# A change to a kernel

A Trainium2 kernel in Tile for eight cores. Each change is traced through the code before it is run; then its result is given, and at the end why.

## The inputs

From the reference program:

~~~python
kernel_name = 'mk_conv_preact_d1_conv_nchw8_9882b9'
_drawn_inputs = setup_float32
def setup_float32(seed: int = 0):
    np.random.seed(seed)
    _w = jnp.asarray
    def _rec_inputs():
        import jax
        import jax.numpy as jnp
        _gk = jax.random.key(0)
        x = -0.000125 + 0.9999 * jax.random.normal(jax.random.fold_in(_gk, 1), (32, 8, 256, 512), jnp.float32)
        return x
    x = _rec_inputs()
    def _L0_conv_setup():
        import jax, jax.numpy as jnp
        import numpy as np
        T, B, N, D = (32, 8, 256, 512)
        TAU = 2.0
        VTH = 1.0
        ALPHA = 4.0
        def _spike(v):
            s = jax.nn.sigmoid(ALPHA * v)
            return s + jax.lax.stop_gradient((v > 0).astype(v.dtype) - s)
        key = jax.random.key(0)
        k0, k1, k2 = jax.random.split(key, 3)
        scale = 1.0 / np.sqrt(D)
        return {'x': jax.random.normal(k0, (T, B, N, D), jnp.float32), 'tr_mx': jnp.zeros((B, N, D), jnp.float32), 'W_lif': jax.random.normal(k1, (D, D), jnp.float32) * scale, 'b_lif': jnp.zeros((D,), jnp.float32), 'W_rec': jax.random.normal(k2, (D, D), jnp.float32) * scale, 'b_rec': jnp.zeros((D,), jnp.float32)}
    _L0_conv_all = _L0_conv_setup()
    _L0_conv_in = {k: v for k, v in _L0_conv_all.items() if k in ('tr_mx', 'W_lif', 'b_lif', 'W_rec', 'b_rec', )}
    del _L0_conv_all
    return {
        "x": x,
        "L0_conv_tr_mx": _L0_conv_in["tr_mx"],
        "L0_conv_W_lif": _L0_conv_in["W_lif"],
        "L0_conv_b_lif": _L0_conv_in["b_lif"],
        "L0_conv_W_rec": _L0_conv_in["W_rec"],
        "L0_conv_b_rec": _L0_conv_in["b_rec"],
    }
def setup_float32(seed=0):
    import zlib
    import numpy as np
    out = dict(_drawn_inputs(seed))
    spreads = {'L0_conv_tr_mx': (0.0, 0.587), 'L0_conv_b_lif': (0.0, 0.1), 'L0_conv_b_rec': (0.0, 0.1)}
    factors = {}
    for name, (base, spread) in spreads.items():
        noise = np.random.default_rng([zlib.crc32(name.encode()), seed]).standard_normal(out[name].shape)
        drawn = base * np.exp(spread * noise) if base else spread * noise
        out[name] = jnp.asarray(drawn.astype(out[name].dtype))
    for name, factor in factors.items():
        out[name] = (out[name] * factor).astype(out[name].dtype)
    return out
def setup_inputs():
    return {k: jnp.asarray(v).astype(jnp.bfloat16) for k, v in setup_float32(0).items()}
~~~

## The kernel

This version passes the check below.

~~~python
import ml_dtypes
import numpy as np
from concourse import bass, mybir
from concourse.libnrt import (
    PhysicalAddress,
    get_dma_mask_from_physical,
    logical_to_physical_core_id,
)
A = mybir.AluOpType
AF = mybir.ActivationFunctionType
ET = mybir.EngineType
BF = mybir.dt.bfloat16
F32 = mybir.dt.float32
T, B, N, D = 32, 8, 256, 512
NARM = 256
RING = 5
EARLY = 12
CHUNK = 4
BATCHES = [1, 1, 1, 1, 2, 2, 2, 2, 4, 8, 8]
LOCAL = 4
SUMMED = 6
def input_shard_spec():
    return {
        "x": (None, ("core_a", "core_b"), None, None),
        "L0_conv_tr_mx": (("core_a", "core_b", "hbm"), None, None),
    }
def _consts():
    c = np.zeros((128, 40), np.float32)
    c[:, 0:32] = 2.0 ** np.arange(32)[None, :]
    c[:, 32] = 1.0
    c[65, 33] = -1.0
    return c
def _constb():
    c = np.zeros((128, 384), np.float32)
    c[:, 0:128] = np.eye(128)
    c[:, [128 + 64, 128 + 65, 128 + 96]] = -1.0
    c[:, [256 + 0, 256 + 32]] = 1.0
    return c.astype(ml_dtypes.bfloat16)
def _sel():
    s = np.zeros((8, 8, 128), np.float32)
    for r in range(8):
        s[r, 2 * (r // 2) : 2 * (r // 2) + 2, :] = 1.0 / (2 * N * D)
    return s.reshape(64, 128)
def kernel(tc, ins, outs):
    nc = tc.nc
    x, out = ins["x"], outs[0]
    consts = nc.inline_tensor(_consts(), name="gn_consts")
    constb = nc.inline_tensor(_constb(), name="gn_constb")
    seld = nc.inline_tensor(_sel(), name="gn_sel")
    pid = nc.sync.partition_id()
    own = pid % 2
    batch_of, starts = {}, []
    t0 = 0
    for j, n in enumerate(BATCHES):
        starts.append(t0)
        for t in range(t0, t0 + n):
            batch_of[t] = j
        t0 += n
    with (
        tc.tile_pool(name="const", bufs=1) as cp,
        tc.tile_pool(name="work", bufs=2) as wp,
        tc.tile_pool(name="pst", bufs=1, space=bass.MemoryType.PSUM) as pst,
        tc.tile_pool(name="ps1", bufs=2, space=bass.MemoryType.PSUM) as ps1,
        tc.tile_pool(name="ps2", bufs=2, space=bass.MemoryType.PSUM) as ps2,
        tc.tile_pool(name="pss", bufs=1, space=bass.MemoryType.PSUM) as pss,
    ):
        ring = [cp.tile([128, 8, 2 * D], BF, name=f"ring{i}") for i in range(RING)]
        recvs = {j: cp.tile([8, 2 * n], F32, name=f"recv{j}") for j, n in enumerate(BATCHES) if starts[j] >= LOCAL}
        xs, xo = {}, {}
        cst = cp.tile([128, 40], F32, name="cst")
        onesn = cp.tile([128, 128], F32, name="onesn")
        half = cp.tile([128, 32], F32, name="half")
        cbf = cp.tile([128, 384], BF, name="cbf")
        sel = cp.tile([8, 128], F32, name="sel")
        wl = cp.tile([128, 4, D], BF, name="wl")
        wr = cp.tile([128, 4, D], BF, name="wr")
        bl = cp.tile([1, D], BF, name="bl")
        br = cp.tile([128, 2, D], BF, name="br")
        lst = cp.tile([128, D], BF, name="lst")
        warm = cp.tile([128, 512], BF, name="warm")
        ident = cbf[:, 0:128]
        for t in range(T):
            xs[t] = cp.tile([128, 2 * D], BF, name=f"x{t}")
        chunks = [list(range(t, min(T, t + CHUNK))) for t in range(EARLY, T, CHUNK)]
        def load_x(t):
            src = x[t, bass.ds(own, 1)].rearrange("o (p q) d -> p (o q d)", q=2)
            nc.sync.dma_start(out=xs[t][:], in_=src)
        def load_other(t):
            src = x[t, bass.ds(1 - own, 1)].rearrange("o (p q) d -> p (o q d)", q=2)
            xo[t] = wp.tile([128, 2 * D], BF, name=f"xo{t}", tag="xo", bufs=4)
            nc.sync.dma_start(out=xo[t][:], in_=src)
        with (
            tc.collective(
                replica_groups=[list(range(8))],
                shared_outs=[r[:] for r in ring] + [r[:] for r in recvs.values()] + [xs[t][:] for t in range(EARLY, T)],
                sems=len(BATCHES) + 2 * RING + 1 + len(chunks),
            ) as cc,
            tc.manual_schedule(),
        ):
            st_sems = cc.sems[: len(BATCHES)]
            arr_sems = cc.sems[len(BATCHES) : len(BATCHES) + RING]
            credits = cc.sems[len(BATCHES) + RING : len(BATCHES) + 2 * RING]
            told = cc.sems[len(BATCHES) + 2 * RING]
            fed = cc.sems[len(BATCHES) + 2 * RING + 1 :]
            parts = {}
            negm, rstd, rs2, R = {}, {}, {}, {}
            def part(j, o=""):
                if (j, o) not in parts:
                    parts[j, o] = cp.tile([128, 2 * BATCHES[j]], F32, name=f"part{o}{j}")
                return parts[j, o]
            def add_up(t, src, o="", on_dve=False):
                j = batch_of[t]
                i = t - starts[j]
                p = part(j, o)[:, i : i + 1]
                if on_dve:
                    jd = wp.tile([128, 2 * D], BF, name="jd", bufs=1)
                    nc.vector.tensor_scalar(jd[:], src[:], 1.0, 0.0, op0=A.mult, op1=A.add, accum_out=p)
                else:
                    ja = wp.tile([128, 2 * D], BF, name="ja", bufs=1)
                    nc.scalar.activation(ja[:], src[:], AF.Identity, accum_out=p)
            def square_up(t, src, o=""):
                j = batch_of[t]
                n, i = BATCHES[j], t - starts[j]
                ja = wp.tile([128, 2 * D], BF, name="ja", bufs=1)
                nc.scalar.activation(ja[:], src[:], AF.Square, accum_out=part(j, o)[:, n + i : n + i + 1])
            def stats_send(j):
                n = BATCHES[j]
                loc = pss.tile([1, 2 * n], F32, name="loc", tag="st")
                nc.tensor.matmul(loc[:], cst[:, 32:33], part(j)[:], start=True, stop=True)
                mine = cp.tile([1, 2 * n], F32, name=f"mine{j}")
                nc.scalar.copy(mine[:], loc[:])
                inc = cc.remote_dma_broadcast_einops(
                    recvs[j][:], mine[:], remote_sem=st_sems[j], repeat="R p f -> S (R p) f"
                )
                cc.wait_inc(st_sems[j], inc, acquire=[recvs[j][:]])
            def stats_finish(j):
                n, s0 = BATCHES[j], starts[j]
                tot = pss.tile([128, 2 * n], F32, name="tot", tag="st")
                if s0 < LOCAL:
                    nc.tensor.matmul(tot[:], onesn[:], part(j)[:], start=True, stop=False)
                    nc.tensor.matmul(tot[:], onesn[:], part(j, "o")[:], start=False, stop=True)
                else:
                    nc.tensor.matmul(tot[:], sel[:], recvs[j][:], start=True, stop=True)
                ms = cp.tile([128, 2 * n], F32, name=f"ms{j}")
                m, e2 = ms[:, 0:n], ms[:, n : 2 * n]
                nm = cp.tile([128, n], F32, name=f"nm{j}")
                ve = cp.tile([128, n], F32, name=f"ve{j}")
                rd = cp.tile([128, n], F32, name=f"rd{j}")
                r2 = cp.tile([128, n], F32, name=f"r2{j}")
                sd = cp.tile([128, n], F32, name=f"sd{j}")
                rr = cp.tile([128, n], BF, name=f"rr{j}")
                for i in range(n):
                    t = s0 + i
                    negm[t] = nm[:, i : i + 1]
                    rstd[t] = rd[:, i : i + 1]
                    rs2[t] = r2[:, i : i + 1]
                    R[t] = rr[:, i : i + 1]
                nc.vector.tensor_copy(ms[:], tot[:])
                yield
                nc.vector.scalar_tensor_tensor(ve[:], m, -1.0, m, op0=A.mult, op1=A.mult)
                nc.vector.tensor_scalar(nm[:], m, -1.0, None, op0=A.mult)
                yield
                nc.vector.tensor_tensor(ve[:], ve[:], e2, op=A.add)
                nc.vector.tensor_copy(rr[64:128, :], ms[64:128, 0:n])
                yield
                nc.vector.tensor_scalar(ve[:], ve[:], 0.0, 1e-5, op0=A.max, op1=A.add)
                nc.vector.tensor_tensor(rr[96:128, :], ms[96:128, 0:n], rr[96:128, :], op=A.subtract)
                nc.gpsimd.tensor_tensor(rd[:], ve[:], half[:, 0:n], op=A.pow)
                yield
                nc.vector.tensor_tensor(sd[:], ve[:], rd[:], op=A.mult)
                nc.vector.tensor_tensor(r2[:], rd[:], cst[:, s0 : s0 + n], op=A.mult)
                yield
                nc.vector.tensor_copy(rr[0:64, :], sd[0:64, :])
                yield
                nc.vector.tensor_tensor(rr[32:64, :], sd[32:64, :], rr[32:64, :], op=A.subtract)
            pending = []
            def small(k=1):
                for _ in range(k):
                    while pending:
                        try:
                            next(pending[0])
                            break
                        except StopIteration:
                            pending.pop(0)
            xT, xm, p1, g = {}, {}, {}, {}
            state = {}
            def transposed(src):
                pt = pst.tile([128, 4, 256], BF, name="pt")
                for k in range(4):
                    for q in range(2):
                        nc.tensor.transpose(
                            pt[:, k, q * 128 : (q + 1) * 128], src[:, q * D + k * 128 : q * D + (k + 1) * 128], ident
                        )
                return pt
            def first(t):
                pt = transposed(xs[t])
                xT[t] = wp.tile([128, 4, 256], BF, name="xT", bufs=5)
                if t == 0:
                    nc.vector.tensor_scalar(
                        xT[t][:], pt[:], 1.0, 0.0, op0=A.mult, op1=A.add, accum_out=part(0)[:, 0:1]
                    )
                elif t < SUMMED:
                    i = t - starts[batch_of[t]]
                    nc.scalar.activation(
                        xT[t][:], pt[:], AF.Identity, accum_out=part(batch_of[t])[:, i : i + 1]
                    )
                else:
                    nc.scalar.activation(xT[t][:], pt[:], AF.Copy)
            def center(t):
                xm[t] = wp.tile([128, 4, 256], BF, name="xm")
                nc.scalar.activation(xm[t][:], xT[t][:], AF.Identity, bias=negm[t])
            def shifted(t):
                nc.gpsimd.tensor_tensor(xs[t][:], xs[t][:], br[:].rearrange("p q d -> p (q d)"), op=A.add)
            def product_raw(t, part=range(4)):
                if t not in p1:
                    p1[t] = ps1.tile([128, 4, 256], F32, name="p1")
                for e in part:
                    for k in range(4):
                        nc.tensor.matmul(
                            p1[t][:, e, :],
                            wl[:, k, e * 128 : (e + 1) * 128],
                            xT[t][:, k, :],
                            start=(k == 0 and e % 2 == 0),
                            stop=False,
                        )
            def product_bias(t):
                for e in range(4):
                    nc.tensor.matmul(
                        p1[t][:, e, :],
                        lst[:, e * 128 : (e + 1) * 128],
                        R[t].broadcast_to([128, 256]),
                        start=False,
                        stop=(e % 2 == 1),
                    )
            def charge(t):
                Y = wp.tile([128, 4, 256], F32, name="Y", bufs=1)
                nc.vector.scalar_tensor_tensor(Y[:], p1[t][:], rs2[t], state["u"][:], op0=A.mult, op1=A.add)
                state["Y"] = Y
            def gate(t):
                g[t] = wp.tile([128, 4, 256], BF, name="g")
                nc.vector.scalar_tensor_tensor(
                    g[t][:], state["Y"][:], float(2.0 ** (t + 1)), xm[t][:], op0=A.is_le, op1=A.mult
                )
            def reset(t):
                u = wp.tile([128, 4, 256], F32, name="u")
                nc.vector.scalar_tensor_tensor(
                    u[:], state["Y"][:], float(2.0 ** (t + 1)), state["Y"][:], op0=A.is_le, op1=A.mult
                )
                state["u"] = u
            p2s = {}
            def second(t):
                for q in range(2):
                    p2 = ps2.tile([128, D], F32, name="p2")
                    for k in range(4):
                        nc.tensor.matmul(
                            p2[:], g[t][:, k, q * 128 : (q + 1) * 128], wr[:, k, :], start=(k == 0), stop=(k == 3)
                        )
                    p2s[t, q] = p2
            def final(t, q):
                nc.vector.scalar_tensor_tensor(
                    ring[t % RING][:, 0, q * D : (q + 1) * D],
                    p2s.pop((t, q))[:],
                    rstd[t],
                    xs[t][:, q * D : (q + 1) * D],
                    op0=A.mult,
                    op1=A.add,
                )
            def phys(lg, r, par):
                return PhysicalAddress.from_phys(logical_to_physical_core_id(lg - lg % 8 + r, par, trn_type="TRN2"))
            def engines_for(me, peers):
                masks = {i: get_dma_mask_from_physical(me.phys, peers[i].phys) for i in range(1, 8)}
                engs = {}
                for i in sorted(masks, key=lambda i: bin(masks[i]).count("1")):
                    engs[i] = next(e for e in range(16) if masks[i] >> e & 1 and e not in engs.values())
                return engs
            feeds = {2 * c + 2: c for c in range(len(chunks))}
            def ship(t):
                s, nxt = t % RING, (t + 1) % RING
                slot = ring[s]
                for arm in tc.SwitchCoreId([ET.Pool], n=NARM):
                    lg, par = arm.logical, arm.node_id_4 & 1
                    r = lg % 8
                    peers = [phys(lg, i, par) for i in range(8)]
                    c = feeds.get(t)
                    if c is not None and r == 1:
                        mask = get_dma_mask_from_physical(arm.pa.phys, peers[0].phys)
                        for i in chunks[c]:
                            cc.remote_dma(
                                xs[i][:],
                                xo[i][:],
                                remote_sem=fed[c],
                                pid=peers[0].pnc,
                                routing_id=peers[0].rid,
                                dma_engine_mask=mask,
                            )
                    if c is not None and r == 0:
                        mask = get_dma_mask_from_physical(peers[1].phys, arm.pa.phys)
                        cc.wait_inc(
                            fed[c], len(chunks[c]) * bin(mask).count("1"), acquire=[xs[i][:] for i in chunks[c]]
                        )
                    if r != 0:
                        mask = get_dma_mask_from_physical(arm.pa.phys, peers[0].phys)
                        if t >= RING:
                            cc.wait_inc(credits[s], 1, block_collective=True)
                        cc.remote_dma(
                            slot[:, r, :],
                            slot[:, 0, :],
                            remote_sem=arr_sems[s],
                            pid=peers[0].pnc,
                            routing_id=peers[0].rid,
                            dma_engine_mask=mask,
                        )
                    else:
                        if t == 0:
                            cc.wait_entry_barrier(synchronizes=[slot[:]])
                        if RING <= t + 1 < T:
                            engs = engines_for(arm.pa, peers)
                            cc.remote_sem_update(
                                credits[nxt],
                                pid=peers[1].pnc,
                                routing_id=peers[1].rid,
                                dma_engine_mask=1 << engs[1],
                                release=[ring[nxt][:]],
                                local_sem=told,
                            )
                            cc.remote_dma_fused(
                                [
                                    bass.RemoteDMATransfer(
                                        dma_engine_mask=1 << engs[i],
                                        srcs=[],
                                        dsts=[
                                            bass.Dst(None, rid=peers[i].rid, pnc=peers[i].pnc, write_sem=credits[nxt].sem)
                                        ],
                                        alu_op=bass.HOSTGEN_ALU_COPY,
                                    )
                                    for i in range(2, 8)
                                ],
                                local_sem=told,
                            )
                        if t == T - 1:
                            cc.wait_inc(told, 7 * (T - RING), block_collective=True)
                        tot = sum(bin(get_dma_mask_from_physical(p.phys, peers[0].phys)).count("1") for p in peers[1:])
                        cc.wait_inc(arr_sems[s], tot, acquire=[slot[:]])
            def store(t):
                with tc.If(pid == 0):
                    nc.sync.dma_start(out=out[t].rearrange("b (p q) d -> p b (q d)", q=2), in_=ring[t % RING][:])
            nc.vector.memset(warm[:], 0.0)
            nc.vector.memset(onesn[:], 1.0 / (2 * N * D))
            nc.vector.memset(half[:], -0.5)
            wact = cp.tile([128, 8], F32, name="wact")
            nc.vector.memset(wact[:], 0.0)
            mem = cp.tile([128, 2 * D], BF, name="mem")
            nc.scalar.dma_start(out=cbf[:], in_=constb[:, :])
            nc.scalar.dma_start(out=wl[:], in_=ins["L0_conv_W_lif"][:, :].rearrange("(k p) e -> p k e", p=128))
            nc.scalar.dma_start(out=bl[:], in_=ins["L0_conv_b_lif"][:].rearrange("(o d) -> o d", o=1))
            nc.scalar.activation(wact[:], wact[:], AF.Square)
            load_x(0)
            load_other(0)
            nc.gpsimd.dma_start(out=cst[:], in_=consts[:, :])
            nc.sync.dma_start(out=mem[:], in_=ins["L0_conv_tr_mx"][0].rearrange("(p q) d -> p (q d)", q=2))
            load_x(1)
            load_other(1)
            load_x(2)
            load_other(2)
            nc.sync.dma_start(out=wr[:], in_=ins["L0_conv_W_rec"][:, :].rearrange("(k p) e -> p k e", p=128))
            nc.sync.dma_start(
                out=br[:],
                in_=ins["L0_conv_b_rec"][:].rearrange("(o q d) -> o q d", o=1, q=1).broadcast_to([128, 2, D]),
            )
            nc.sync.dma_start(out=sel[:], in_=seld[bass.ds(pid * 8, 8), :])
            load_x(3)
            load_other(3)
            for t in range(4, EARLY):
                load_x(t)
            wps = ps2.tile([128, D], F32, name="p2")
            for i in range(9):
                nc.tensor.matmul(wps[:], warm[:, 0:128], warm[:], start=True, stop=True)
            rows = ps2.tile([128, D], F32, name="p2")
            for k in range(4):
                nc.tensor.matmul(rows[:], cbf[:, 128:256], wl[:, k, :], start=(k == 0), stop=False)
            nc.tensor.matmul(rows[:], cbf[0:1, 256:384], bl[:], start=False, stop=True)
            first(0)
            square_up(0, xs[0])
            add_up(0, xo[0], "o", True)
            square_up(0, xo[0], "o")
            product_raw(0, range(2))
            memt = transposed(mem)
            u0 = wp.tile([128, 4, 256], F32, name="u")
            nc.vector.tensor_copy(u0[:], memt[:])
            state["u"] = u0
            fin = stats_finish(0)
            for _ in range(4):
                next(fin)
            product_raw(0, range(2, 4))
            rowh = wp.tile([128, D], BF, name="rowh", bufs=1)
            nc.scalar.copy(rowh[:], rows[:])
            nc.vector.scalar_tensor_tensor(lst[:], rowh[:], cst[:, 33:34], rows[:], op0=A.mult, op1=A.add)
            for _ in fin:
                pass
            center(0)
            shifted(0)
            first(1)
            product_bias(0)
            square_up(1, xs[1])
            square_up(1, xo[1], "o")
            add_up(1, xo[1], "o", True)
            done = LOCAL
            to_send = []
            def ahead(k):
                nonlocal done
                for _ in range(k):
                    if done < T:
                        if done < SUMMED:
                            first(done)
                        else:
                            add_up(done, xs[done])
                        square_up(done, xs[done])
                        done += 1
                        if done == T or batch_of[done] != batch_of[done - 1]:
                            to_send.append(batch_of[done - 1])
            def send_ready():
                while to_send:
                    stats_send(to_send.pop(0))
            def paced(t):
                if t % 2 == 0 or t // 2 >= len(chunks):
                    return
                c = chunks[t // 2]
                nc.sync.keepalive_nop([nc.sync.lower_ap(xm[t][:])])
                with tc.If(pid != 0):
                    for i in c:
                        load_x(i)
                for i in c:
                    xo[i] = wp.tile([128, 2 * D], BF, name=f"xo{i}", tag="xo", bufs=4)
                with tc.If(pid == 1):
                    for i in c:
                        nc.sync.dma_start(out=xo[i][:], in_=x[i, 0].rearrange("(p q) d -> p (q d)", q=2))
            def ship_out(t):
                ship(t)
                store(t)
            for t in range(T):
                late = t < LOCAL
                paced(t)
                charge(t)
                if late:
                    product_raw(t + 1)
                    if t + 2 >= SUMMED or t + 2 < LOCAL:
                        first(t + 2)
                    if t + 2 < LOCAL:
                        square_up(t + 2, xs[t + 2])
                        square_up(t + 2, xo[t + 2], "o")
                    send_ready()
                    gate(t)
                    reset(t)
                    if starts[batch_of[t + 1]] == t + 1:
                        pending.append(stats_finish(batch_of[t + 1]))
                        small()
                    second(t)
                    small(3)
                    final(t, 0)
                    if t + 2 < LOCAL:
                        add_up(t + 2, xo[t + 2], "o", True)
                    small(9)
                    product_bias(t + 1)
                    final(t, 1)
                    center(t + 1)
                    ship_out(t)
                    shifted(t + 1)
                    ahead(1 if t < 2 else 2)
                    continue
                if t + 2 < T:
                    j = batch_of[t + 2]
                    if starts[j] == t + 2:
                        pending.append(stats_finish(j))
                        small()
                    if t + 2 >= SUMMED:
                        first(t + 2)
                if t > LOCAL:
                    final(t - 1, 1)
                    ship_out(t - 1)
                small()
                gate(t)
                small()
                if t + 1 < T:
                    center(t + 1)
                    shifted(t + 1)
                    product_raw(t + 1)
                    product_bias(t + 1)
                second(t)
                send_ready()
                reset(t)
                small()
                final(t, 0)
                small(9)
                ahead(2 if t % 2 or t in (4, 8) else 1)
            final(T - 1, 1)
            ship_out(T - 1)
~~~

## The check

Each version is built for the chip and then run in the instruction-level simulator with its race detector on. The run must end, and the outputs must be finite and agree with the reference within bounds. A version can fail by a data race, a semaphore race, a deadlock, NaN or inf, wrong values, a read of memory that it has not written, or a refusal by the build. The simulator fills memory that was never written with NaN and refuses most reads of bytes that still belong to an earlier tile. Tile gives a tile its slot at its first write; tiles of one tag take their slots in the order in which the code first writes them, while other ready work may be reordered; a deadlock over slots is found when the kernel is built.

## Change 1, to the kernel above

~~~diff
--- before.py
+++ after.py
@@ -16,9 +16,10 @@
 RING = 5
 EARLY = 12
 CHUNK = 4
-BATCHES = [1, 1, 1, 1, 2, 2, 2, 2, 4, 8, 8]
-LOCAL = 4
-SUMMED = 6
+BATCHES = [1, 1, 1, 1] + [2] * 14
+LOCAL = 3
+LEAD = 5
+XT = 19
 def input_shard_spec():
     return {
         "x": (None, ("core_a", "core_b"), None, None),
@@ -79,8 +80,12 @@
         lst = cp.tile([128, D], BF, name="lst")
         warm = cp.tile([128, 512], BF, name="warm")
         ident = cbf[:, 0:128]
+        mem = cp.tile([128, 2 * D], BF, name="mem", tag="xx", bufs=XT)
         for t in range(T):
-            xs[t] = cp.tile([128, 2 * D], BF, name=f"x{t}")
+            if t < EARLY:
+                xs[t] = cp.tile([128, 2 * D], BF, name=f"x{t}", tag="xx", bufs=XT)
+            else:
+                xs[t] = cp.tile([128, 2 * D], BF, name=f"x{t}")
         chunks = [list(range(t, min(T, t + CHUNK))) for t in range(EARLY, T, CHUNK)]
         def load_x(t):
             src = x[t, bass.ds(own, 1)].rearrange("o (p q) d -> p (o q d)", q=2)
@@ -93,15 +98,17 @@
             tc.collective(
                 replica_groups=[list(range(8))],
                 shared_outs=[r[:] for r in ring] + [r[:] for r in recvs.values()] + [xs[t][:] for t in range(EARLY, T)],
-                sems=len(BATCHES) + 2 * RING + 1 + len(chunks),
+                sems=len(recvs) + 2 * RING + 2 + len(chunks),
             ) as cc,
             tc.manual_schedule(),
         ):
-            st_sems = cc.sems[: len(BATCHES)]
-            arr_sems = cc.sems[len(BATCHES) : len(BATCHES) + RING]
-            credits = cc.sems[len(BATCHES) + RING : len(BATCHES) + 2 * RING]
-            told = cc.sems[len(BATCHES) + 2 * RING]
-            fed = cc.sems[len(BATCHES) + 2 * RING + 1 :]
+            sems = list(cc.sems)
+            st_sems = {j: sems.pop() for j in recvs}
+            arr_sems = [sems.pop() for _ in range(RING)]
+            credits = [sems.pop() for _ in range(RING)]
+            fed = [sems.pop() for _ in chunks]
+            told = sems.pop()
+            arr_half = sems.pop()
             parts = {}
             negm, rstd, rs2, R = {}, {}, {}, {}
             def part(j, o=""):
@@ -165,13 +172,19 @@
                 yield
                 nc.vector.tensor_scalar(ve[:], ve[:], 0.0, 1e-5, op0=A.max, op1=A.add)
                 nc.vector.tensor_tensor(rr[96:128, :], ms[96:128, 0:n], rr[96:128, :], op=A.subtract)
-                nc.gpsimd.tensor_tensor(rd[:], ve[:], half[:, 0:n], op=A.pow)
-                yield
-                nc.vector.tensor_tensor(sd[:], ve[:], rd[:], op=A.mult)
-                nc.vector.tensor_tensor(r2[:], rd[:], cst[:, s0 : s0 + n], op=A.mult)
-                yield
-                nc.vector.tensor_copy(rr[0:64, :], sd[0:64, :])
-                yield
+                if n == 1:
+                    nc.gpsimd.tensor_tensor(rd[:], ve[:], half[:, 0:n], op=A.pow)
+                    yield
+                    nc.vector.tensor_tensor(rr[0:64, :], ve[0:64, :], rd[0:64, :], op=A.mult)
+                    nc.vector.tensor_tensor(sd[:], ve[:], rd[:], op=A.mult)
+                    nc.vector.tensor_tensor(r2[:], rd[:], cst[:, s0 : s0 + n], op=A.mult)
+                else:
+                    nc.scalar.activation(sd[:], ve[:], AF.Sqrt)
+                    yield
+                    nc.vector.tensor_copy(rr[0:64, :], sd[0:64, :])
+                    nc.vector.reciprocal(rd[:], sd[:])
+                    yield
+                    nc.vector.tensor_tensor(r2[:], rd[:], cst[:, s0 : s0 + n], op=A.mult)
                 nc.vector.tensor_tensor(rr[32:64, :], sd[32:64, :], rr[32:64, :], op=A.subtract)
             pending = []
             def small(k=1):
@@ -194,18 +207,13 @@
                 return pt
             def first(t):
                 pt = transposed(xs[t])
-                xT[t] = wp.tile([128, 4, 256], BF, name="xT", bufs=5)
+                xT[t] = cp.tile([128, 4, 256], BF, name=f"xT{t}", tag="xx", bufs=XT)
+                i = t - starts[batch_of[t]]
+                total = part(batch_of[t])[:, i : i + 1]
                 if t == 0:
-                    nc.vector.tensor_scalar(
-                        xT[t][:], pt[:], 1.0, 0.0, op0=A.mult, op1=A.add, accum_out=part(0)[:, 0:1]
-                    )
-                elif t < SUMMED:
-                    i = t - starts[batch_of[t]]
-                    nc.scalar.activation(
-                        xT[t][:], pt[:], AF.Identity, accum_out=part(batch_of[t])[:, i : i + 1]
-                    )
+                    nc.vector.tensor_scalar(xT[t][:], pt[:], 1.0, 0.0, op0=A.mult, op1=A.add, accum_out=total)
                 else:
-                    nc.scalar.activation(xT[t][:], pt[:], AF.Copy)
+                    nc.scalar.activation(xT[t][:], pt[:], AF.Identity, accum_out=total)
             def center(t):
                 xm[t] = wp.tile([128, 4, 256], BF, name="xm")
                 nc.scalar.activation(xm[t][:], xT[t][:], AF.Identity, bias=negm[t])
@@ -242,7 +250,7 @@
                     g[t][:], state["Y"][:], float(2.0 ** (t + 1)), xm[t][:], op0=A.is_le, op1=A.mult
                 )
             def reset(t):
-                u = wp.tile([128, 4, 256], F32, name="u")
+                u = wp.tile([128, 4, 256], F32, name="u", bufs=1)
                 nc.vector.scalar_tensor_tensor(
                     u[:], state["Y"][:], float(2.0 ** (t + 1)), state["Y"][:], op0=A.is_le, op1=A.mult
                 )
@@ -274,9 +282,10 @@
                     engs[i] = next(e for e in range(16) if masks[i] >> e & 1 and e not in engs.values())
                 return engs
             feeds = {2 * c + 2: c for c in range(len(chunks))}
-            def ship(t):
+            def ship(t, half=None):
                 s, nxt = t % RING, (t + 1) % RING
-                slot = ring[s]
+                slot = ring[s][:] if half is None else ring[s][:, :, half * D : (half + 1) * D]
+                arrived = arr_half if half == 0 else arr_sems[s]
                 for arm in tc.SwitchCoreId([ET.Pool], n=NARM):
                     lg, par = arm.logical, arm.node_id_4 & 1
                     r = lg % 8
@@ -305,14 +314,14 @@
                         cc.remote_dma(
                             slot[:, r, :],
                             slot[:, 0, :],
-                            remote_sem=arr_sems[s],
+                            remote_sem=arrived,
                             pid=peers[0].pnc,
                             routing_id=peers[0].rid,
                             dma_engine_mask=mask,
                         )
                     else:
-                        if t == 0:
-                            cc.wait_entry_barrier(synchronizes=[slot[:]])
+                        if half == 0:
+                            cc.wait_entry_barrier(synchronizes=[ring[s][:]])
                         if RING <= t + 1 < T:
                             engs = engines_for(arm.pa, peers)
                             cc.remote_sem_update(
@@ -340,20 +349,23 @@
                         if t == T - 1:
                             cc.wait_inc(told, 7 * (T - RING), block_collective=True)
                         tot = sum(bin(get_dma_mask_from_physical(p.phys, peers[0].phys)).count("1") for p in peers[1:])
-                        cc.wait_inc(arr_sems[s], tot, acquire=[slot[:]])
-            def store(t):
+                        cc.wait_inc(arrived, tot, acquire=[slot])
+            def store(t, half=None):
+                dst = out[t].rearrange("b (p q) d -> p b (q d)", q=2)
+                src = ring[t % RING][:]
+                if half is not None:
+                    dst, src = (v[:, :, half * D : (half + 1) * D] for v in (dst, src))
                 with tc.If(pid == 0):
-                    nc.sync.dma_start(out=out[t].rearrange("b (p q) d -> p b (q d)", q=2), in_=ring[t % RING][:])
+                    nc.sync.dma_start(out=dst, in_=src)
             nc.vector.memset(warm[:], 0.0)
             nc.vector.memset(onesn[:], 1.0 / (2 * N * D))
             nc.vector.memset(half[:], -0.5)
             wact = cp.tile([128, 8], F32, name="wact")
             nc.vector.memset(wact[:], 0.0)
-            mem = cp.tile([128, 2 * D], BF, name="mem")
             nc.scalar.dma_start(out=cbf[:], in_=constb[:, :])
             nc.scalar.dma_start(out=wl[:], in_=ins["L0_conv_W_lif"][:, :].rearrange("(k p) e -> p k e", p=128))
             nc.scalar.dma_start(out=bl[:], in_=ins["L0_conv_b_lif"][:].rearrange("(o d) -> o d", o=1))
-            nc.scalar.activation(wact[:], wact[:], AF.Square)
+            nc.scalar.activation(wact[:], wact[:], AF.Sqrt)
             load_x(0)
             load_other(0)
             nc.gpsimd.dma_start(out=cst[:], in_=consts[:, :])
@@ -368,32 +380,31 @@
                 in_=ins["L0_conv_b_rec"][:].rearrange("(o q d) -> o q d", o=1, q=1).broadcast_to([128, 2, D]),
             )
             nc.sync.dma_start(out=sel[:], in_=seld[bass.ds(pid * 8, 8), :])
-            load_x(3)
-            load_other(3)
-            for t in range(4, EARLY):
+            for t in range(3, EARLY):
                 load_x(t)
             wps = ps2.tile([128, D], F32, name="p2")
             for i in range(9):
                 nc.tensor.matmul(wps[:], warm[:, 0:128], warm[:], start=True, stop=True)
+            first(0)
+            square_up(0, xs[0])
+            add_up(0, xo[0], "o", True)
+            square_up(0, xo[0], "o")
             rows = ps2.tile([128, D], F32, name="p2")
             for k in range(4):
                 nc.tensor.matmul(rows[:], cbf[:, 128:256], wl[:, k, :], start=(k == 0), stop=False)
             nc.tensor.matmul(rows[:], cbf[0:1, 256:384], bl[:], start=False, stop=True)
-            first(0)
-            square_up(0, xs[0])
-            add_up(0, xo[0], "o", True)
-            square_up(0, xo[0], "o")
+            rowh = wp.tile([128, D], BF, name="rowh", tag="jd", bufs=1)
+            nc.scalar.copy(rowh[:], rows[:])
+            square_up(1, xs[1])
             product_raw(0, range(2))
-            memt = transposed(mem)
-            u0 = wp.tile([128, 4, 256], F32, name="u")
-            nc.vector.tensor_copy(u0[:], memt[:])
-            state["u"] = u0
             fin = stats_finish(0)
             for _ in range(4):
                 next(fin)
+            memt = transposed(mem)
+            u0 = wp.tile([128, 4, 256], F32, name="u", bufs=1)
+            nc.scalar.activation(u0[:], memt[:], AF.Copy)
+            state["u"] = u0
             product_raw(0, range(2, 4))
-            rowh = wp.tile([128, D], BF, name="rowh", bufs=1)
-            nc.scalar.copy(rowh[:], rows[:])
             nc.vector.scalar_tensor_tensor(lst[:], rowh[:], cst[:, 33:34], rows[:], op0=A.mult, op1=A.add)
             for _ in fin:
                 pass
@@ -401,26 +412,8 @@
             shifted(0)
             first(1)
             product_bias(0)
-            square_up(1, xs[1])
             square_up(1, xo[1], "o")
             add_up(1, xo[1], "o", True)
-            done = LOCAL
-            to_send = []
-            def ahead(k):
-                nonlocal done
-                for _ in range(k):
-                    if done < T:
-                        if done < SUMMED:
-                            first(done)
-                        else:
-                            add_up(done, xs[done])
-                        square_up(done, xs[done])
-                        done += 1
-                        if done == T or batch_of[done] != batch_of[done - 1]:
-                            to_send.append(batch_of[done - 1])
-            def send_ready():
-                while to_send:
-                    stats_send(to_send.pop(0))
             def paced(t):
                 if t % 2 == 0 or t // 2 >= len(chunks):
                     return
@@ -434,63 +427,58 @@
                 with tc.If(pid == 1):
                     for i in c:
                         nc.sync.dma_start(out=xo[i][:], in_=x[i, 0].rearrange("(p q) d -> p (q d)", q=2))
-            def ship_out(t):
-                ship(t)
-                store(t)
+            def ship_out(t, half=None):
+                ship(t, half)
+                store(t, half)
+            order = {0: [2, 3], 1: [4, 5], 2: [6, 7]}
             for t in range(T):
-                late = t < LOCAL
                 paced(t)
+                late = t < LEAD - 1
                 charge(t)
+                if t + 1 < T:
+                    product_raw(t + 1)
+                if not late:
+                    if t > LEAD - 1:
+                        final(t - 1, 1)
+                        ship_out(t - 1)
+                    if t + 1 < T:
+                        product_bias(t + 1)
+                for i in order.get(t, [t + LEAD]):
+                    if i < T:
+                        first(i)
+                        square_up(i, xs[i])
+                        if i < LOCAL:
+                            square_up(i, xo[i], "o")
+                for i in order.get(t - 1, [t - 1 + LEAD]) if t > 0 else []:
+                    if i < T and i >= LOCAL and (i == T - 1 or batch_of[i + 1] != batch_of[i]):
+                        stats_send(batch_of[i])
+                if t + 2 < T and starts[batch_of[t + 2]] == t + 2 and t + 2 > LEAD:
+                    pending.append(stats_finish(batch_of[t + 2]))
+                    small()
+                gate(t)
+                small()
+                if not late and t + 1 < T:
+                    center(t + 1)
+                    shifted(t + 1)
+                reset(t)
+                if late and starts[batch_of[t + 1]] == t + 1:
+                    pending.append(stats_finish(batch_of[t + 1]))
+                    small()
+                second(t)
+                if late and t + 2 < LOCAL:
+                    add_up(t + 2, xo[t + 2], "o", True)
+                small()
+                final(t, 0)
                 if late:
-                    product_raw(t + 1)
-                    if t + 2 >= SUMMED or t + 2 < LOCAL:
-                        first(t + 2)
-                    if t + 2 < LOCAL:
-                        square_up(t + 2, xs[t + 2])
-                        square_up(t + 2, xo[t + 2], "o")
-                    send_ready()
-                    gate(t)
-                    reset(t)
-                    if starts[batch_of[t + 1]] == t + 1:
-                        pending.append(stats_finish(batch_of[t + 1]))
-                        small()
-                    second(t)
-                    small(3)
-                    final(t, 0)
-                    if t + 2 < LOCAL:
-                        add_up(t + 2, xo[t + 2], "o", True)
+                    if t == 0:
+                        ship_out(t, 0)
+                    small(2)
+                    final(t, 1)
                     small(9)
                     product_bias(t + 1)
-                    final(t, 1)
                     center(t + 1)
-                    ship_out(t)
+                    ship_out(t, 1 if t == 0 else None)
                     shifted(t + 1)
-                    ahead(1 if t < 2 else 2)
-                    continue
-                if t + 2 < T:
-                    j = batch_of[t + 2]
-                    if starts[j] == t + 2:
-                        pending.append(stats_finish(j))
-                        small()
-                    if t + 2 >= SUMMED:
-                        first(t + 2)
-                if t > LOCAL:
-                    final(t - 1, 1)
-                    ship_out(t - 1)
-                small()
-                gate(t)
-                small()
-                if t + 1 < T:
-                    center(t + 1)
-                    shifted(t + 1)
-                    product_raw(t + 1)
-                    product_bias(t + 1)
-                second(t)
-                send_ready()
-                reset(t)
-                small()
-                final(t, 0)
                 small(9)
-                ahead(2 if t % 2 or t in (4, 8) else 1)
             final(T - 1, 1)
             ship_out(T - 1)
~~~

### Trace

1. The diff, in order.
   - Constants: `BATCHES` becomes four ones and fourteen twos (18 batches, sum 32). `LOCAL = 3`, and `LEAD` and `XT` are new.
   - `mem`, `x0..x11` and every `xT` share tag "xx" with 19 slots.
   - Semaphores are popped from a list, with a new `arr_half`.
   - `stats_finish` splits: pow for n == 1, ScalarE Sqrt plus `reciprocal` for n == 2.
   - `first` always accumulates a total.
   - `u` gets one slot, and `rowh` moves to tag "jd".
   - `ship` and `store` take a half, used at t = 0.
   - The prelude is reordered, and `u0` is written by ScalarE.
   - `ahead` and `send_ready` go, and the main loop is rewritten.

2. Semaphore count. `recvs` holds j with `starts[j] >= 3`, so j = 3..17, which is 15. Requested: 15 + 10 + 2 + 5 = 32. Popped: 15 + 5 + 5 + 5 + 1 + 1 = 32. The list empties exactly.

3. Does tag "xx" deadlock or lose data? First writes run x0, mem, x1..x11 (13 tiles), then xT0, xT1 (prelude), xT2, xT3 (t=0), xT4, xT5 (t=1). That fills 19 slots.
   - xT6 at t=2 takes x0's place at worst. x0's last read is `final(0, 1)`, written at t=0. xT7 follows mem, last read by `transposed(mem)` in the prelude.
   - xT8 at t=3 follows x1, finished by `final(1, 1)` at t=1. Generally xT(7+i) comes at t = 2+i and follows x_i. For i ≥ 4 its last reader, `final(i, 1)`, stands in iteration i+1. xT18 at t=13 follows x11, done at t=12.
   - xT19 follows xT0, long since read by `product_raw` and `center`.
   
   Each release precedes its reuse in code, and the remotely written x12..x31 keep tiles of their own.

4. Are all statistics written before use?
   - Batch 0: `first(0)`, two squares and `add_up(0, xo[0], "o", True)` precede `stats_finish(0)`.
   - Batch 1: `square_up(1, xs[1])`, `first(1)` and both "o" entries are in the prelude; the finish is at t=0.
   - Batch 2: `first(2)`, `square_up` on both sources and `add_up(2, ...)` are at t=0; the finish is at t=1.
   - x3 now uses received sums, so dropping `load_other(3)` leaves no reader of `xo[3]`.

5. Sends against finishes. At t=1 the list is `order[0] = [2, 3]`: 2 is below LOCAL, and 3 ends batch 3, so it is sent. At t=2, 5 sends batch 4. At t=3, 7 sends batch 5. From t=4, i = t+4, so odd t sends; the last is i=31 at t=27. Finishes: batch 3 at t=2, batch 4 at t=3, batch 5 at t=4 (`t + 2 > LEAD` is 6 > 5), then start s at t = s-2 against a send at s-3. Every send comes first.

6. The new generator has five yields for n = 2 and four for n = 1. In the prelude, four `next` calls run through pow, and the `for` finishes. In the loop `small(9)` drains before `product_bias(t + 1)` in late trips. At t=5 `R[6]` comes from batch 5, drained at the end of t=4; at t=4 `R[5]` comes from batch 4, drained at t=3.

7. Values of the Sqrt branch: `sd` is the root of variance plus 1e-5, `rr[0:64]` its bf16 part, `rd` its reciprocal, and `rr[32:64]` the remainder. `ve` is clamped at zero before 1e-5 is added, so no division by zero. The Trainium skill recommends VectorE's reciprocal together with a Sqrt ACTIVATE in place of Rsqrt. In the n == 1 branch `rr[0:64]` is `ve*rd` rounded, equal to rounding `sd`. Operands share start partitions.

8. Single slots. `charge(t)` reads old `u`; `reset(t)` writes the next `u` from `Y` only, so one slot suffices. For "jd": `add_up(0)`, then `rowh`, then the `lst` instruction that reads it, then `add_up(1)`. The reader stands before the next writer.

9. PSUM slots. p1 takes 4 banks, pt 1, p2 2, st 1: eight as before. `product_raw(t + 1)` after `charge(t)` needs p1[t-1], freed by `charge(t-1)`. `second(t)` needs `final(t-1, 1)`, which stands earlier in trip t or in trip t-1. Tag "st": each `loc` is copied out by ScalarE and each `tot` by the first step, run at the append since `pending` is empty then. `memt` follows xT0's read of pt and precedes `first(1)`.

10. Half shipping. At t=0, half 0 covers `[:, :, 0:512]` with `arr_half`, half 1 the rest with `arr_sems[0]`. Each wait uses the mask total, and each sender posts once per semaphore. Could the later use of `arr_sems[0]` by `ship(5)` mix in? A sender waits on `credits[0]`, given with `release=[ring[nxt][:]]` in `ship(4)`, after both stores and both waits. `final(0, 1)` writes only the upper half of row 0, disjoint from the half-0 transfer. The barrier on ring[0] may delay it, but peers' half-0 sends need nothing from that instruction.

11. Cross-core order. All cores run the same Pool sequence outside the arms of `SwitchCoreId`. Core 0 gives the credit for t+1 before waiting for arrivals of t. At t=1, `stats_send(3)` stands before `ship(1)` everywhere. `ship(4)` sits in trip 5, and its credit serves `ship(5)` in trip 6. No cycle appears.

12. Feeding. `xo` first writes: 0, 1, 2, 12, 13 and on; xo[13] needs xo[0], read in the prelude. Chunk 0 arrives by `ship(2)` and `first(12)` is at t=7; chunk 4 by `ship(10)` in trip 11, and `first(28)` is at t=23. `shifted(i)` follows both `first(i)` and `square_up(i, xs[i])`, so the transposes and squares see unbiased x.

13. Space near the limit, in bytes per partition. Ring 81920, constants and weights 15392, xx 38912, x12..31 40960, xo 8192, ja and jd 4096, xm, Y, u, g 16384: 205856. The small tiles are 15 `recv` tiles, 21 `part`, 15 `mine`, 126 for seven tiles in 18 batches, and `wact`: 178 at 32 bytes is 5696. Total 211552, under about 212,800. Against the passing version the large tiles change by +2048 - 4096 - 1024 = -3072, and the added small tiles cost about 2 KiB, so the footprint does not rise.

14. Forecast: no fault was found. The riskiest new access is xT reusing x slots under "xx"; it closes with `final(t - 1, 1)` standing ahead of `first(i)` in each trip from t = 5 on, and with step 3 for the earlier reuses. The half transfer closes with its own `arr_half`. A pass is expected, with residual doubt over the tight space and the barrier's new position.

Verdict before the run: it passes the check (chance of passing: 84 in 100).

### Result

The version passed the check.

## Why change 1 passed

A near version read memory that it had not written, or went out of bounds:

~~~text
concourse.bass_interp.WorkerFailure: Worker process crashed during simulation: 2 (exit code 1), 5 (exit code 1), 8 (exit code 1)
Worker 2 raised RuntimeError: Attempt to read data for sbuf tensor rr5_2281 (id: 185) accessed memory that's uninitialized
(The other workers' errors are in this exception's `raised`, and on stderr.)
~~~

From that version to this one:

~~~diff
--- before.py
+++ after.py
@@ -453,4 +453,7 @@
                     if i < T and i >= LOCAL and (i == T - 1 or batch_of[i + 1] != batch_of[i]):
                         stats_send(batch_of[i])
+                if t + 2 < T and starts[batch_of[t + 2]] == t + 2 and t + 2 > LEAD:
+                    pending.append(stats_finish(batch_of[t + 2]))
+                    small()
                 gate(t)
                 small()
@@ -478,7 +481,4 @@
                     shifted(t + 1)
                 small(9)
-                if t + 2 < T and starts[batch_of[t + 2]] == t + 2 and t + 2 > LEAD:
-                    pending.append(stats_finish(batch_of[t + 2]))
-                    small()
             final(T - 1, 1)
             ship_out(T - 1)
~~~

The tightest point is `R[t]`, the column of `rr` that `product_bias` reads. From trip 4 on, `product_bias(t + 1)` runs before `gate(t)`, so batch statistics must be complete when the previous trip ends.

Here `pending.append(stats_finish(batch_of[t + 2]))` stands before `gate(t)`. Batch 5 starts at 6, so it is appended in trip 4. That trip then issues three single `small()` calls (the first with the append) and ends with `small(9)`. The n = 2 generator has five yields, so it ends within trip 4, and trip 5 reads `R[6]` from a written `rr5`.

The near version appended after the closing `small(9)`, so only one step ran: the copy into `ms`. Trip 5 then issued `product_bias(6)` before any further `small()`, while nothing had written `rr5`. That is the tensor the message names, `rr5_2281`. Batch 4 escaped because its finish is appended in late trip 3 and drained there, so batch 5 is the first to fail.

The deciding rule is from the code and the message: a generator writes only as far as it has been stepped, and an unwritten read by a matmul such as those of `product_bias` is refused.

The trace in hindsight. The forecast was right. Step 6 decided it: it found "at t=5 `R[6]` comes from batch 5, drained at the end of t=4", which is exactly the order the near version broke. Step 5's send-before-finish table supports it. Step 14 ranked the "xx" slot reuse as riskiest; the near run shows that the place of the finish was fragile too, and step 6 had closed it. 

The result settles, for the checker, the doubts about space (211552 of about 212,800 bytes) and about the barrier on `ring[s][:]` at half 0. The barrier is not settled for a chip; not run.

To carry over. When a change moves a consumer such as `product_bias` to the start of a trip, count the generator steps issued between the append of its producer and that read, for the first batch that takes the new path.
